# A change to a kernel

A Trainium2 kernel in raw Bass. Each change is traced through the code before it is run; then its result is given, and at the end why.

## The inputs

From the reference program:

~~~python
kernel_name = 'mk_gnn_ffn_d1_gnn_r32_57d9bd'
~~~

The reference program's inputs, by name, type and shape:

~~~text
x: float32 [3125, 256]
src: int32 [53125]
dst: int32 [53125]
edge_type_16: int32 [53125]
edge_weight1: float32 [53125, 1]
L0_gnn_weight: float32 [16, 256, 256]
L0_ffn_Wr: float32 [256, 8]
L0_ffn_br: float32 [8]
L0_ffn_W1: float32 [8, 256, 512]
L0_ffn_b1: float32 [8, 512]
L0_ffn_W2: float32 [8, 512, 256]
L0_ffn_b2: float32 [8, 256]
L0_ffn_gamma: float32 [256]
L0_ffn_beta: float32 [256]
~~~

## The kernel

This version passes the check below. Parts that the changes do not touch are left out, as marked.

~~~python
import numpy as np
import concourse.bass as bass
from concourse import mybir
from contextlib import ExitStack
F32 = mybir.dt.float32
F32R = mybir.dt.float32r
I32 = mybir.dt.int32
U32 = mybir.dt.uint32
ALU = mybir.AluOpType
ACT = mybir.ActivationFunctionType
AX = mybir.AxisListType
P = 128
N_NODES, D = 3125, 256
N_RELS = 16
N_EDGES = 53125
N_EXPERTS, D_FF, TOP_K = 8, 512, 2
LN_EPS = 1e-5
CAPACITY = float(-(-N_NODES * 5 // (4 * N_EXPERTS)))
KH = D // P
NT = -(-N_NODES // P)
LAST = N_NODES - (NT - 1) * P
TROW = N_RELS * D
NCG = TROW // 512
CHUNK = 512
NCH = -(-N_EDGES // CHUNK)
CT = CHUNK // P
TAIL = N_EDGES - (NCH - 1) * CHUNK
SLOTS = 4
WIN = 64
# ... lines 30 to 35 stand in the diff
NQ = TOP_K * NF
NU = NQ // 2
# ... lines 38 to 43 stand in the diff
    table = nc.dram_tensor("table", [NT * P * N_RELS, D], F32, kind="Internal").ap()
    table_tiles = table.rearrange("(t p r) d -> t p (r d)", p=P, r=N_RELS)
    ctx = ExitStack()
    with ctx:
        base = [16512]
        def region(nbytes):
            at = base[0]
# ... lines 51 to 53 left out
        def at(name, shape, dtype, offset):
            return nc.alloc_sbuf_tensor_at(name, shape, dtype, offset=offset)
        def sb(name, shape, dtype=F32):
            return at(name, shape, dtype, region(4 * int(np.prod(shape[1:]))))
        def sem(name):
            return ctx.enter_context(nc.semaphore(name))
        x = sb("x", [P, NT, D])
        acc = sb("acc", [P, KH, ACOLS])
        ident = sb("ident", [P, P])
        minus_half = sb("minus_half", [P, LG])
        eps = sb("eps", [P, LG])
        gamma = sb("gamma", [P, D])
        beta = sb("beta", [P, D])
        wr = sb("wr", [P, KH, N_EXPERTS])
        b1t = sb("b1t", [P, N_EXPERTS * NF])
        b1s = sb("b1s", [P, NQ])
        stat = sb("stat", [P, LG, 6])
# ... lines 71 to 79 stand in the diff
        iota = sb("iota", [P, WIN])
        idx_col = sb("idx_col", [P, NCH, CT], I32)
        norm_col = sb("norm_col", [P, NCH, CT])
        idx_now = sb("idx_now", [P, SLOTS, CT], I32)
        w0_row = sb("w0_row", [1, NCH + 1], I32)
# ... lines 85 to 91 stand in the diff
        r_big = region(65536)
        w_hi = at("w_hi", [P, NCG, KH, 512], F32R, r_big)
        w_lo = at("w_lo", [P, NCG, KH, 512], F32R, r_big + 32768)
        w1_hi = at("w1_hi", [P, TOP_K, KH, D_FF], F32R, r_big)
        w1_lo = at("w1_lo", [P, TOP_K, KH, D_FF], F32R, r_big + 8192)
        w2_hi = at("w2_hi", [P, NQ, D], F32R, r_big + 16384)
# ... lines 98 to 104 stand in the diff
        z = at("z", [P, 2, 2, D], F32, r_cols)
        r_sel = region(4096)
        sel = at("sel", [P, SLOTS, CT, WIN], F32, r_sel)
# ... lines 108 to 110 left out
        t_stage = at("t_stage", [P, 2, TROW], F32, r_stage)
        xl = at("xl", [P, 2 * NG, D], F32, r_stage)
        fb_iota = at("fb_iota", [P, NFB, FBW], F32, r_stage + 1600)
# ... lines 114 to 117 left out
        src_rows = at("src_rows", [NCH, CHUNK], I32, r_gather)
        rel_rows = at("rel_rows", [NCH, CHUNK], I32, r_gather + 2048)
        dst_rows = at("dst_rows", [NCH, CHUNK], I32, r_gather + 4096)
        norm_rows = at("norm_rows", [NCH, CHUNK], F32, r_gather + 6144)
# ... lines 122 to 127 left out
        b1_rows = sb("b1_rows", [N_EXPERTS * NF, P])
        w0_rows = sb("w0_rows", [NCH, 2])
        ones = sb("ones", [P, P])
        mean_sum = sb("mean_sum", [P, KH, NT])
# ... lines 132 to 136 left out
        w_cols = sb("w_cols", [P, TOP_K])
        b2c = sb("b2c", [P, D])
# ... lines 139 to 148 stand in the diff
        pool_step = sem("pool_step")
        consts_ready = sem("consts_ready")
        whi_ready, wlo_even, wlo_odd = sem("whi_ready"), sem("wlo_even"), sem("wlo_odd")
        stat_ready, mv_ready, rstd_ready, xn_ready = sem("stat_ready"), sem("mv_ready"), sem("rstd_ready"), sem("xn_ready")
        tp_ready, hthi_ready, htlo_ready = sem("tp_ready"), sem("hthi_ready"), sem("htlo_ready")
        mm_done, even_out, odd_out = sem("mm_done"), sem("even_out"), sem("odd_out")
        t_written = [sem("t_written0"), sem("t_written1")]
        edge_math, dve_meta, meta_tp, meta_copied = sem("edge_math"), sem("dve_meta"), sem("meta_tp"), sem("meta_copied")
        idx_copied, acc_zeroed = sem("idx_copied"), sem("acc_zeroed")
        idx_now_ready = sem("idx_now_ready")
        gathered = [sem(f"gathered{k}") for k in range(SLOTS)]
        sel_ready, chunk_summed, acc_added = sem("sel_ready"), sem("chunk_summed"), sem("acc_added")
# ... lines 161 to 166 stand in the diff
        mean_ready, logits_ready, route, exp_done = sem("mean_ready"), sem("logits_ready"), sem("route"), sem("exp_done")
        idx_ready = sem("idx_ready")
        w1_got = [sem(f"w1_got{e}") for e in range(TOP_K)]
        w2_got = [sem(f"w2_got{e}") for e in range(TOP_K)]
        b2_got = sem("b2_got")
        wts_ready, wcol_ps, wcol_ready, b2_ps, b2_ready = (
            sem("wts_ready"), sem("wcol_ps"), sem("wcol_ready"), sem("b2_ps"), sem("b2_ready"))
        b1_tp, b1t_ready, b1s_ready = sem("b1_tp"), sem("b1t_ready"), sem("b1s_ready")
# ... lines 175 to 180 left out
        rstd3_ready, zn_ready, o_ready = sem("rstd3_ready"), sem("zn_ready"), sem("o_ready")
        fin_step = sem("fin_step")
        out_written = [sem("out_written0"), sem("out_written1")]
        block = ctx.enter_context(nc.Block())
        def nop_waits(engine):
            engine.nop(nofuse=True)
        def flat(a):
            return a.rearrange("(c e) -> c e", e=CHUNK)
        @block.sync
# ... lines 190 to 201 stand in the diff
            sp.dma_start(x[full:LAST, NT - 1, :], x_in[(NT - 1) * P + full:N_NODES, :]).then_inc(x_in_sem, 16)
            def store_table(t, b):
# ... lines 204 to 213 stand in the diff
                sp.dma_start(w1_raw[:, k, :, :], w1_in.rearrange("e (h p) f -> e p h f", p=P)[e]
                             ).then_inc(w1_got[k], 16)
                sp.dma_start(w2_raw[:, k * NF:(k + 1) * NF, :], w2_in.rearrange("e (j p) d -> e p j d", p=P)[e]
                             ).then_inc(w2_got[k], 16)
                sp.dma_start(b2_pair[0:1, k, :], b2_in[bass.ds(e, 1), :]).then_inc(b2_got, 16)
            def store_out(gi, b, full_group):
                sp.wait_ge(o_ready, gi + 1)
# ... lines 221 to 233 left out
        def _(pool):
            steps = [0]
            def after(ins):
                steps[0] += 1
                ins.then_inc(pool_step, 1)
                pool.wait_ge(pool_step, steps[0])
            nc.gpsimd.memset(x[:, NT - 1, :], 0.0).then_inc(x_zeroed, 1)
            pool.wait_ge(x_zeroed, 1)
            lo = NCH // 32 * 32
# ... lines 243 to 252 left out
            def rstd_pool(var, out_ap, n, half, ready, step_at):
                nc.gpsimd.tensor_tensor(var_eps[:, 0:n], var, eps[:, 0:n], ALU.add).then_inc(pool_step, 1)
                pool.wait_ge(pool_step, step_at)
                nc.gpsimd.tensor_tensor(out_ap, var_eps[:, 0:n], half, ALU.pow).then_inc(ready, 1)
# ... lines 257 to 259 left out
            for c in range(1, NCG, 2):
                pool.wait_ge(w_in_sem[c], 16 * KH)
                pool.wait_ge(whi_ready, c + 1)
                nc.gpsimd.tensor_tensor(w_lo[:, c, :, :], w_raw[:, c, :, :], w_hi[:, c, :, :].bitcast(F32),
                                        ALU.subtract).then_inc(wlo_odd, 1)
            pool.wait_ge(mv_ready, 2)
            pool.wait_ge(rstd_ready, 1)
# ... lines 267 to 272 stand in the diff
            base_steps = steps[0]
            def rstd_tile(t, b):
# ... lines 275 to 283 left out
            nc.gpsimd.memset(acc[:], 0.0).then_inc(acc_zeroed, 1)
            pool.wait_ge(edges_in, 4 * 3 * 16)
            nc.gpsimd.tensor_copy(srcf_rows[:], src_rows[:])
            nc.gpsimd.tensor_copy(relf_rows[:], rel_rows[:])
# ... lines 288 to 294 stand in the diff
                nop_waits(pool)
                for j in range(CT):
# ... lines 297 to 306 left out
            for k in range(SLOTS):
                pool.wait_ge(gathered[k], 64 * (NCH // SLOTS))
            pool.wait_ge(chunk_summed, NCH + SLOTS)
            missed = pool.value_load(w0_row[0:1, NCH:NCH + 1], min_val=0, max_val=1)
            with pool.If(missed):
                with pool.Fori(0, NCH) as c:
                    pool.wait_ge(fb_summed, c * NFB)
                    nc.gpsimd.tensor_copy(idx_now[:, 0, :], idx_col[:, bass.ds(c, 1), :].rearrange("p a b -> p (a b)")
                                          ).then_inc(fb_step, 1)
# ... lines 316 to 340 stand in the diff
                                        ).then_inc(xlb_ready, 1)
            def rstd_out(gi, b, n, step_at):
# ... lines 343 to 345 left out
            def finish(gi, b, n):
# ... lines 347 to 349 left out
                bc = lambda a: a[:].unsqueeze(1).to_broadcast([P, n, D])
                nc.gpsimd.tensor_tensor(ob, zb, bc(gamma), ALU.mult).then_inc(fin_step, 1)
                pool.wait_ge(fin_step, gi * 2 + 1)
# ... lines 353 to 359 stand in the diff
                pool.wait_ge(w2hi_ready, k + 1)
                half = slice(k * NF, k * NF + NF)
                nc.gpsimd.tensor_tensor(w2_lo[:, half, :], w2_raw[:, half, :], w2_hi[:, half, :].bitcast(F32),
                                        ALU.subtract).then_inc(w2lo_ready, 1)
            pool.wait_ge(b2_ready, 1)
            pool.wait_ge(bc_in, 32)
            pool.wait_ge(xl_ready, NT)
            add_b2(0, 2)
            base_steps = steps[0]
# ... lines 369 to 383 left out
            step(12, 0)
            finish(12, 0, 1)
# ... lines 386 to 405 stand in the diff
            def evacuate(t, b, c):
                act.wait_ge(mm_done, t * NCG + (c + 1))
                nc.scalar.activation(t_stage[:, b, c * 512:(c + 1) * 512], bank[c % 4][:], ACT.Copy
                                     ).then_inc(even_out, 1)
            act.wait_ge(w_in_sem[0], 16 * KH)
            nc.scalar.activation(w_hi[:, 0, :, :], w_raw[:, 0, :, :], ACT.Copy).then_inc(whi_ready, 1)
            hi_part(0, 0)
# ... lines 413 to 434 stand in the diff
            act.wait_ge(meta_tp, 1)
            nc.scalar.activation(idx_col[:], tile_cols(5), ACT.Copy).then_inc(idx_copied, 1)
# ... lines 437 to 468 stand in the diff
            act.wait_ge(route, 10)
            nc.scalar.activation(rt[:, 8, :], rt[:, 6, :], ACT.Exp, bias=rt[:, 7, 0:1], accum_out=rt[:, 9, 0:1]
                                 ).then_inc(exp_done, 1)
            act.wait_ge(route, 14)
            nc.scalar.activation(rt[:, 13, 0:TOP_K], rt[:, 11, 0:TOP_K], ACT.Exp, bias=rt[:, 12, 0:1],
                                 accum_out=rt[:, 14, 0:1]).then_inc(exp_done, 1)
            act.wait_ge(idx_ready, 1)
            for k in range(TOP_K):
# ... lines 477 to 483 stand in the diff
            for k in range(TOP_K):
                act.wait_ge(w2s_ready, k + 1)
                half = slice(k * NF, k * NF + NF)
                nc.scalar.activation(w2_hi[:, half, :], w2_raw[:, half, :], ACT.Copy).then_inc(w2hi_ready, 1)
# ... lines 488 to 509 left out
        def _(dve):
# ... lines 511 to 514 left out
            def stats(t, b):
                nc.vector.bn_stats(stat[:, 0, :], x[:, bass.ds(t, 1), :].rearrange("p a d -> p (a d)")
                                   ).then_inc(stat_ready, 1)
                dve.wait_ge(stat_ready, t + 1)
                nop_waits(dve)
                nc.vector.bn_aggr(mv1[:, b, :], stat[:, 0, :]).then_inc(mv_ready, 1)
            def norm(t, b):
                dve.wait_ge(rstd_ready, t + 1)
                dve.wait_ge(tp_ready, t)
                nc.vector.tensor_scalar(xn[:], x[:, bass.ds(t, 1), :].rearrange("p a d -> p (a d)"),
                                        mv1[:, b, 0:1], rstd1[:, bass.ds(t, 1)],
                                        ALU.subtract, ALU.mult).then_inc(xn_ready, 1)
            def lo_part(t, b):
                dve.wait_ge(hthi_ready, t + 1)
                nc.vector.tensor_tensor(ht_lo[:, b, :], bank[4][:, 0:D], ht_hi[:, b, :].bitcast(F32), ALU.subtract
                                        ).then_inc(htlo_ready, 1)
            def evacuate(t, b, c):
                dve.wait_ge(mm_done, t * NCG + (c + 1))
                nc.vector.tensor_copy(t_stage[:, b, c * 512:(c + 1) * 512], bank[c % 4][:]).then_inc(odd_out, 1)
# ... lines 534 to 555 stand in the diff
                evacuate(t, b, 3)
                evacuate(t, b, 5)
# ... lines 558 to 566 stand in the diff
                ins.then_inc(dve_meta, 1)
                dve.wait_ge(dve_meta, meta[0])
            dve.wait_ge(edge_math, 1)
            after(nc.vector.tensor_reduce(w0_rows[:, 0:1], dstf_rows[:], AX.X, ALU.min))
            after(nc.vector.tensor_scalar(pos_rows[:], dstf_rows[:], w0_rows[:, 0:1], None, ALU.subtract))
            after(nc.vector.tensor_scalar(srcf_rows[:], dstf_rows[:], float(NO_NODE // 2), None, ALU.is_lt))
# ... lines 573 to 578 stand in the diff
            dve.wait_ge(meta_tp, 3)
            nc.vector.tensor_copy(rel_pos[:], tile_cols(6)).then_inc(meta_copied, 1)
            dve.wait_ge(meta_tp, 4)
            nc.vector.tensor_copy(dst_col[:], tile_cols(5)).then_inc(meta_copied, 1)
            dve.wait_ge(meta_tp, 5)
            nc.vector.tensor_copy(w0_row[:, 0:NCH], bank[4][0:1, 256:256 + NCH]).then_inc(meta_copied, 1)
            nc.vector.tensor_scalar(w0_row[:, NCH:NCH + 1], bank[4][0:1, 256 + NCH:257 + NCH], 0.5, None, ALU.is_gt
                                    ).then_inc(meta_copied, 1)
# ... lines 587 to 618 stand in the diff
                    dve.wait_ge(fb_added, done)
                    filled += n
                nc.vector.scalar_tensor_tensor(out=fb_norm[:], in0=rel_pos[:], scalar=float(WIN), in1=norm_col[:],
                                               op0=ALU.is_ge, op1=ALU.mult).then_inc(fb_added, 1)
                done += 1
                dve.wait_ge(fb_added, done)
                with dve.Fori(0, NCH) as c:
                    with dve.Fori(0, NFB) as w:
# ... lines 627 to 633 left out
                        for h in range(KH):
                            cols = acc[:, h, bass.ds(w * FBW, FBW)]
# ... lines 636 to 683 stand in the diff
            dve.wait_ge(logits_ready, 1)
            dve.wait_ge(consts_in, 48)
            routed(V.tensor_tensor(rt[:, 0, :], bank[5][0:1, 0:N_EXPERTS], br[:], ALU.add))
# ... lines 687 to 779 left out
            step(12, 0)
            norm_out(12, 0, 1)
        @block.tensor
        def _(pe):
            pe.sem_inc(chunk_summed, SLOTS)
            pe.sem_inc(acc_tp, 2)
            pe.sem_inc(ffn2_done, 2)
            mm = nc.tensor.matmul
            def split_product(out_ap, a_hi, a_lo, b_hi, b_lo, first, last):
                mm(out_ap, a_lo, b_hi, start=first, stop=False)
                mm(out_ap, a_hi, b_lo, start=False, stop=False)
                return mm(out_ap, a_hi, b_hi, start=False, stop=last)
            def transposes(t, ready, src, bank_ap, done):
                pe.wait_ge(ready, t + 1)
                for h in range(KH):
                    last = nc.tensor.transpose(bank_ap[:, h * P:(h + 1) * P], src[:, h * P:(h + 1) * P], ident[:])
                last.then_inc(done, 1)
            def tile_a(t, b, last=False):
                pe.wait_ge(htlo_ready, t + 1)
                for c in range(NCG):
                    if c == NCG // 2 and not last:
                        transposes(t + 1, xn_ready, xn, bank[4], tp_ready)
                    pe.wait_ge(wlo_even if c % 2 == 0 else wlo_odd, c // 2 + 1)
                    pe.wait_ge(even_out if c % 2 == 0 else odd_out, t * (NCG // 2) + (c // 2 + 1))
                    for kh in range(KH):
                        rows = slice(kh * P, (kh + 1) * P)
                        done = split_product(bank[c % 4][:], ht_hi[:, b, rows], ht_lo[:, b, rows],
                                             w_hi[:, c, kh, :], w_lo[:, c, kh, :], kh == 0, kh == KH - 1)
                    done.then_inc(mm_done, 1)
# ... lines 809 to 814 left out
            def to_columns(rows, b, done):
                for j in range(CT):
                    last = nc.tensor.transpose(bank[b][:, j * NCH:(j + 1) * NCH], rows[:, j * P:(j + 1) * P],
                                               ident[0:NCH, 0:NCH])
                last.then_inc(done, 1)
# ... lines 820 to 826 stand in the diff
            pe.wait_ge(consts_ready, 1)
            mm(bank[4][0:1, 256:256 + NCH], w0_rows[:, 0:1], ident[0:NCH, 0:NCH], start=True, stop=True)
            mm(bank[4][0:1, 256 + NCH:257 + NCH], w0_rows[:, 1:2], ones[0:NCH, 0:1], start=True, stop=True
               ).then_inc(meta_tp, 1)
            pe.wait_ge(meta_copied, 5)
# ... lines 832 to 839 stand in the diff
                    for h in range(KH):
                        for j in range(CT):
# ... lines 842 to 849 stand in the diff
                        pe.wait_ge(fb_gathered, c * 64 + 64)
                        pe.wait_ge(fb_sel_ready, c * NFB + w + 1)
                        for h in range(KH):
                            for j in range(CT):
# ... lines 854 to 875 stand in the diff
                last = mm(bank[5][0:1, 0:N_EXPERTS], mean[:, h:h + 1], wr[:, h, :], start=h == 0, stop=h == KH - 1)
            last.then_inc(logits_ready, 1)
            pe.wait_ge(wts_ready, TOP_K)
            mm(bank[5][:, 16:16 + TOP_K], ones[0:1, :], rt[:, 15, 0:TOP_K], start=True, stop=True).then_inc(wcol_ps, 1)
# ... lines 880 to 897 left out
            def ffn2(gi, b, n):
                pe.wait_ge(glo_ready, gi * NU + (NU + 2))
                for s in range(n):
                    pe.wait_ge(z_ready, gi * 2 + (s + 1))
                    for q in range(NQ):
                        rows = slice(s * P, (s + 1) * P)
# ... lines 904 to 933 left out
~~~

## The check

Each version is built for the chip and then run in the instruction-level simulator with its race detector on. The run must end, and the outputs must be finite and agree with the reference within bounds. A version can fail by a data race, a semaphore race, a deadlock, NaN or inf, wrong values, a read of memory that it has not written, or a refusal by the build. The simulator fills memory that was never written with NaN and refuses most reads of bytes that still belong to an earlier tile.

## Change 1, to the kernel above

~~~diff
--- before.py
+++ after.py
@@ -30,6 +30,8 @@
 NO_NODE = 1 << 20
 FBW = 400
 NFB = -(-NT * P // FBW)
+NIT = NCH // SLOTS
+LAG = 3
 TG = 2 * P
 NG = -(-NT * P // TG)
 NF = D_FF // P
@@ -38,6 +40,7 @@
 ACOLS = NG * TG
 LG = 5
 NLG = NT // LG
+NEWTON = 11
 assert NT % 2 == 1 and NT == NLG * LG and NCH % SLOTS == 0 and NG == 13
 def gnn_ffn(nc, x_in, src_in, dst_in, rel_in, norm_in, w_in, wr_in, br_in, w1_in, b1_in, w2_in, b2_in,
             gamma_in, beta_in, out):
@@ -71,9 +74,10 @@
         mv1 = sb("mv1", [P, 2, 2])
         var_eps = sb("var_eps", [P, LG])
         rstd1 = sb("rstd1", [P, NT])
-        mv2 = sb("mv2", [P, NT, 2])
-        rstd2 = sb("rstd2", [P, NT])
-        mv2_now = sb("mv2_now", [P, LG, 2])
+        mv2 = sb("mv2", [P, 2])
+        root = sb("root", [P, 3])
+        thr_i = sb("thr_i", [NCH, 2], I32)
+        thr = sb("thr", [NCH, 2])
         mv3 = sb("mv3", [P, 2, 2, 2])
         rstd3 = sb("rstd3", [P, 2 * NG])
         iota_i = sb("iota_i", [P, WIN], I32)
@@ -85,7 +89,7 @@
         xn = sb("xn", [P, D])
         ht_hi = sb("ht_hi", [P, 2, D], F32R)
         ht_lo = sb("ht_lo", [P, 2, D], F32R)
-        acc_stage = sb("acc_stage", [P, 3, D])
+        acc_stage = sb("acc_stage", [P, D])
         xs_hi = sb("xs_hi", [P, 2, KH, TG], F32R)
         xs_lo = sb("xs_lo", [P, 2, KH, TG], F32R)
         g = sb("g", [P, 2, 2, TG])
@@ -98,7 +102,6 @@
         w2_lo = at("w2_lo", [P, NQ, D], F32R, r_big + 24576)
         g_hi = at("g_hi", [P, 2, NQ, TG], F32R, r_big + 32768)
         g_lo = at("g_lo", [P, 2, NQ, TG], F32R, r_big + 49152)
-        xn_group = at("xn_group", [P, LG, D], F32, r_big)
         r_cols = region(4096)
         rel_pos = at("rel_pos", [P, NCH, CT], F32, r_cols)
         dst_col = at("dst_col", [P, NCH, CT], F32, r_cols + 1664)
@@ -139,10 +142,8 @@
         br = sb("br", [1, N_EXPERTS])
         pos_rows = at("pos_rows", [NCH, CHUNK], F32, r_gather + 2048)
         miss_rows = at("miss_rows", [NCH, CHUNK], F32, r_gather)
-        RING = [0, 1, 0, 1, 2]
         bank = [ctx.enter_context(nc.psum_tensor(f"bank{i}", [P, 512], F32)) for i in range(8)]
-        ACC_BANKS, XL_BANKS = [bank[0], bank[1], bank[5]], [bank[2], bank[3], bank[6]]
-        x0_in, x_in_sem, edges_in, consts_in = sem("x0_in"), sem("x_in"), sem("edges_in"), sem("consts_in")
+        x0_in, x12_in, x_in_sem, edges_in, consts_in = sem("x0_in"), sem("x12_in"), sem("x_in"), sem("edges_in"), sem("consts_in")
         bc_in = sem("bc_in")
         w_in_sem = [sem(f"w_in{c}") for c in range(NCG)]
         x_zeroed, rows_filled, ident_ready = sem("x_zeroed"), sem("rows_filled"), sem("ident_ready")
@@ -161,6 +162,8 @@
         fb_step, fb_sel_ready, fb_summed, fb_added, fb_gathered = (
             sem("fb_step"), sem("fb_sel_ready"), sem("fb_summed"), sem("fb_added"), sem("fb_gathered"))
         acc_final = sem("acc_final")
+        newton = sem("newton")
+        xn2_ready = sem("xn2_ready")
         staged, acc_tp, x1_ready = sem("staged"), sem("acc_tp"), sem("x1_ready")
         stat2_ready, mv2_ready, rstd2_ready = sem("stat2_ready"), sem("mv2_ready"), sem("rstd2_ready")
         xng_ready, xl_tp, xlt_ready, xl_ready = sem("xng_ready"), sem("xl_tp"), sem("xlt_ready"), sem("xl_ready")
@@ -190,12 +193,15 @@
         def _(sp):
             sp.dma_start(x[:, 0, :], x_in[0:P, :]).then_inc(x0_in, 16)
             for c in range(NCG):
+                if c == NCG // 2:
+                    sp.dma_start(x[:, 1:3, :], x_in[P:3 * P, :].rearrange("(t p) d -> p t d", p=P)).then_inc(x12_in, 16)
                 for kh in range(KH):
                     sp.dma_start(w_raw[:, c, kh, :].rearrange("p (r o) -> p r o", r=2),
                                  w_in[2 * c:2 * c + 2, kh * P:(kh + 1) * P, :].rearrange("r p o -> p r o")
                                  ).then_inc(w_in_sem[c], 16)
-            sp.dma_start(x[:, 1:NT - 1, :],
-                         x_in[P:(NT - 1) * P, :].rearrange("(t p) d -> p t d", p=P)).then_inc(x_in_sem, 16)
+            sp.wait_ge(w_in_sem[NCG - 1], 16 * KH)
+            sp.dma_start(x[:, 3:NT - 1, :],
+                         x_in[3 * P:(NT - 1) * P, :].rearrange("(t p) d -> p t d", p=P)).then_inc(x_in_sem, 16)
             sp.wait_ge(x_zeroed, 1)
             full = LAST // 16 * 16
             sp.dma_start(x[0:full, NT - 1, :], x_in[(NT - 1) * P:(NT - 1) * P + full, :]).then_inc(x_in_sem, 16)
@@ -204,10 +210,16 @@
                 sp.wait_ge(even_out, NCG // 2 * (t + 1) + 2)
                 sp.wait_ge(odd_out, NCG // 2 * (t + 1) + 2)
                 sp.dma_start(table_tiles[t], t_stage[:, b, :]).then_inc(t_written[b], 16)
+            def store_table_in_parts(t, b):
+                for n in range(NCG // 2):
+                    sp.wait_ge(even_out, NCG // 2 * t + n + 3)
+                    sp.wait_ge(odd_out, NCG // 2 * t + n + 3)
+                    part = slice(n * 1024, (n + 1) * 1024)
+                    sp.dma_start(table_tiles[t][:, part], t_stage[:, b, part]).then_inc(t_written[b], 16)
             with sp.Fori(0, NT // 2) as i:
                 for b in range(2):
                     store_table(2 * i + b, b)
-            store_table(NT - 1, 0)
+            store_table_in_parts(NT - 1, 0)
             sp.wait_ge(idx_ready, 1)
             for k in range(TOP_K):
                 e = sp.value_load(top_i[0:1, k:k + 1], min_val=0, max_val=N_EXPERTS - 1)
@@ -267,6 +279,7 @@
             steps[0] += 1
             rstd_pool(mv1[:, 1, 1:2], rstd1[:, 1:2], 1, minus_half[:, 0:1], rstd_ready, steps[0])
             nc.gpsimd.memset(ones[:], 1.0)
+            nc.gpsimd.iota(thr_i[:, 0:1], [[0, 1]], base=0, channel_multiplier=1)
             nc.gpsimd.iota(iota_i[:], [[1, WIN]], base=0, channel_multiplier=0).then_inc(consts_ready, 1)
             pool.wait_ge(consts_ready, 1)
             nc.gpsimd.tensor_copy(iota[:], iota_i[:]).then_inc(consts_ready, 1)
@@ -288,7 +301,7 @@
             after(nc.gpsimd.tensor_copy(dstf_rows[:], dst_rows[:]))
             after(nc.gpsimd.tensor_scalar(idxf_rows[:], srcf_rows[:], float(N_RELS), 0.0, ALU.mult, ALU.add))
             nc.gpsimd.tensor_tensor(idxf_rows[:], idxf_rows[:], relf_rows[:], ALU.add).then_inc(edge_math, 1)
-            pool.wait_ge(t_written[0], 16 * (NT // 2 + 1))
+            pool.wait_ge(t_written[0], 16 * (NT // 2 + NCG // 2))
             pool.wait_ge(t_written[1], 16 * (NT // 2))
             pool.wait_ge(meta_tp, 4)
             def gather(slot, signal):
@@ -316,25 +329,6 @@
                     pool.wait_ge(fb_step, c + 1)
                     gather(0, fb_gathered)
                     pool.wait_ge(fb_gathered, c * 64 + 64)
-            base_steps = steps[0]
-            def rstd_group(gi):
-                pool.wait_ge(mv2_ready, gi + 1)
-                pool.wait_ge(rstd2_ready, gi)
-                rstd_pool(mv2[:, bass.ds(gi * LG, LG), 1], rstd2[:, bass.ds(gi * LG, LG)], LG, minus_half[:],
-                          rstd2_ready, gi + (base_steps + 1))
-            def keep_xl(gi):
-                for j in range(LG):
-                    pool.wait_ge(xng_ready, gi * LG + j + 1)
-                    last = nc.gpsimd.tensor_copy(xl[:, bass.ds(gi * LG + j, 1), :].rearrange("p a b -> p (a b)"),
-                                                 xn_group[:, j, :])
-                    last.then_inc(xl_ready, 1)
-            pool.wait_ge(acc_final, 1)
-            rstd_group(0)
-            with pool.Fori(0, NLG - 1) as gi:
-                rstd_group(gi + 1)
-                keep_xl(gi)
-            keep_xl(NLG - 1)
-            steps[0] = base_steps + NLG
             def add_b2(gi, n):
                 cols = xl[:, bass.ds(gi * 2, n), :]
                 nc.gpsimd.tensor_tensor(cols, cols, b2c[:].unsqueeze(1).to_broadcast([P, n, D]), ALU.add
@@ -353,7 +347,7 @@
                 nc.gpsimd.tensor_tensor(ob, ob, bc(beta), ALU.add).then_inc(fin_step, 1)
                 pool.wait_ge(fin_step, gi * 2 + 2)
                 nc.gpsimd.tensor_tensor(ob, ob, x[:, bass.ds(gi * 2, n), :], ALU.add).then_inc(o_ready, 1)
-            pool.wait_ge(xlt_ready, KH * (NT + 2))
+            pool.wait_ge(xlt_ready, KH * NT)
             nc.gpsimd.tensor_copy(xs_hi[:, 0, :, :], acc[:, :, 0:TG]).then_inc(xshi_ready, 1)
             nc.gpsimd.tensor_copy(xs_hi[:, 1, :, :], acc[:, :, TG:2 * TG]).then_inc(xshi_ready, 1)
             for k in range(TOP_K):
@@ -386,20 +380,7 @@
         @block.scalar
         def _(act):
             act.sem_inc(even_out, 2)
-            act.sem_inc(xlt_ready, 2 * KH)
             act.sem_inc(gelu_done, NU)
-            act.wait_ge(rows_filled, 4)
-            for rows, src in ((src_rows, src_in), (rel_rows, rel_in), (dst_rows, dst_in),
-                              (norm_rows, norm_in.rearrange("e one -> (e one)"))):
-                lo, full = NCH // 32 * 32, NCH - 1
-                act.dma_start(rows[0:lo, :], flat(src[0:lo * CHUNK])).then_inc(edges_in, 16)
-                act.dma_start(rows[lo:full, :], flat(src[lo * CHUNK:full * CHUNK])).then_inc(edges_in, 16)
-                act.dma_start(rows[full:NCH, 0:TAIL], src[full * CHUNK:N_EDGES].unsqueeze(0)).then_inc(edges_in, 16)
-            act.dma_start(b1_rows[:], b1_in.rearrange("e (j p) -> (e j) p", p=P)).then_inc(consts_in, 16)
-            act.dma_start(wr[:], wr_in.rearrange("(h p) e -> p h e", p=P)).then_inc(consts_in, 16)
-            act.dma_start(br[:], br_in.unsqueeze(0)).then_inc(consts_in, 16)
-            act.dma_start(gamma[:], gamma_in.unsqueeze(0).to_broadcast([P, D])).then_inc(bc_in, 16)
-            act.dma_start(beta[:], beta_in.unsqueeze(0).to_broadcast([P, D])).then_inc(bc_in, 16)
             def hi_part(t, b):
                 act.wait_ge(tp_ready, t + 1)
                 nc.scalar.activation(ht_hi[:, b, :], bank[4][:, 0:D], ACT.Copy).then_inc(hthi_ready, 1)
@@ -413,22 +394,34 @@
             for c in range(1, NCG):
                 act.wait_ge(w_in_sem[c], 16 * KH)
                 nc.scalar.activation(w_hi[:, c, :, :], w_raw[:, c, :, :], ACT.Copy).then_inc(whi_ready, 1)
-            act.wait_ge(wlo_even, NCG // 2)
-            act.wait_ge(wlo_odd, NCG // 2)
+                if c in (3, 5, 7):
+                    evacuate(0, 0, c - 3)
+            hi_part(1, 1)
+            evacuate(0, 0, 6)
+            act.wait_ge(rows_filled, 4)
+            for rows, src in ((src_rows, src_in), (rel_rows, rel_in), (dst_rows, dst_in),
+                              (norm_rows, norm_in.rearrange("e one -> (e one)"))):
+                lo, full = NCH // 32 * 32, NCH - 1
+                act.dma_start(rows[0:lo, :], flat(src[0:lo * CHUNK])).then_inc(edges_in, 16)
+                act.dma_start(rows[lo:full, :], flat(src[lo * CHUNK:full * CHUNK])).then_inc(edges_in, 16)
+                act.dma_start(rows[full:NCH, 0:TAIL], src[full * CHUNK:N_EDGES].unsqueeze(0)).then_inc(edges_in, 16)
+            act.dma_start(b1_rows[:], b1_in.rearrange("e (j p) -> (e j) p", p=P)).then_inc(consts_in, 16)
+            act.dma_start(wr[:], wr_in.rearrange("(h p) e -> p h e", p=P)).then_inc(consts_in, 16)
+            act.dma_start(br[:], br_in.unsqueeze(0)).then_inc(consts_in, 16)
+            act.dma_start(gamma[:], gamma_in.unsqueeze(0).to_broadcast([P, D])).then_inc(bc_in, 16)
+            act.dma_start(beta[:], beta_in.unsqueeze(0).to_broadcast([P, D])).then_inc(bc_in, 16)
             def tile_a(t, b, last=False):
-                if isinstance(t, int):
-                    act.wait_ge(t_written[b], 16 * (t // 2))
-                else:
-                    act.wait_ge(t_written[b], t * 8 - 8 * b)
+                act.wait_ge(t_written[b], t * 8 - 8 * b)
                 evacuate(t, b, 0)
                 evacuate(t, b, 2)
                 if not last:
                     hi_part(t + 1, 1 - b)
                 evacuate(t, b, 4)
                 evacuate(t, b, 6)
-            with act.Fori(0, NT // 2) as i:
-                for b in range(2):
-                    tile_a(2 * i + b, b)
+            with act.Fori(0, (NT - 3) // 2) as i:
+                tile_a(2 * i + 1, 1)
+                tile_a(2 * i + 2, 0)
+            tile_a(NT - 2, 1)
             tile_a(NT - 1, 0, last=True)
             def tile_cols(b):
                 return bank[b][:, 0:CT * NCH].rearrange("p (j c) -> p c j", j=CT)
@@ -437,32 +430,46 @@
             act.wait_ge(meta_tp, 2)
             nc.scalar.activation(norm_col[:], tile_cols(7), ACT.Copy).then_inc(meta_copied, 1)
             act.wait_ge(idx_copied, 1)
-            with act.Fori(0, NCH // SLOTS) as i:
+            def place_indices(i):
                 for k in range(SLOTS):
                     act.wait_ge(gathered[k], i * 64)
                     nc.scalar.activation(idx_now[:, k, :], idx_col[:, bass.ds(i * SLOTS + k, 1), :].rearrange(
                         "p a b -> p (a b)"), ACT.Copy).then_inc(idx_now_ready, 1)
+            def stage(t):
+                act.wait_ge(acc_tp, t)
+                nc.scalar.activation(acc_stage[:].rearrange("p (h n) -> p h n", h=KH),
+                                     acc[:, :, bass.ds(t * P, P)], ACT.Copy).then_inc(staged, 1)
+            def keep(t):
+                act.wait_ge(xn2_ready, t + 1)
+                nc.scalar.activation(xl[:, bass.ds(t, 1), :].rearrange("p a d -> p (a d)"), xn[:], ACT.Copy
+                                     ).then_inc(xl_ready, 1)
+                act.wait_ge(xl_tp, t + 1)
+                for h in range(KH):
+                    nc.scalar.activation(acc[:, h, bass.ds(t * P, P)], bank[3][:, h * P:(h + 1) * P], ACT.Copy,
+                                         accum_out=mean_sum[:, h, bass.ds(t, 1)]).then_inc(xlt_ready, 1)
+            act.wait_ge(meta_copied, 5)
+            general = act.value_load(w0_row[0:1, NCH:NCH + 1], min_val=0, max_val=1)
+            with act.If(general):
+                with act.Fori(0, NIT) as i:
+                    place_indices(i)
+                act.wait_ge(acc_final, 1)
+                with act.Fori(0, NT) as t:
+                    stage(t)
+                    keep(t)
+            with act.Else():
+                with act.Fori(0, LAG) as i:
+                    place_indices(i)
+                with act.Fori(0, NIT - LAG) as t:
+                    place_indices(t + LAG)
+                    act.wait_ge(acc_added, t * SLOTS + (LAG * SLOTS + 2))
+                    stage(t)
+                    keep(t)
+                act.wait_ge(acc_added, NCH + 2)
+                for t in range(NIT - LAG, NT):
+                    stage(t)
+                    keep(t)
             act.wait_ge(b1_tp, 1)
             nc.scalar.activation(b1t[:], bank[4][:, 0:N_EXPERTS * NF], ACT.Copy).then_inc(b1t_ready, 1)
-            def stage(t, s):
-                act.wait_ge(acc_tp, t + 1)
-                nc.scalar.activation(acc_stage[:, s, :].rearrange("p (h n) -> p h n", h=KH),
-                                     acc[:, :, bass.ds(t * P, P)], ACT.Copy).then_inc(staged, 1)
-            def transposed(t, j):
-                act.wait_ge(xl_tp, t + 1)
-                for h in range(KH):
-                    nc.scalar.activation(acc[:, h, bass.ds(t * P, P)], XL_BANKS[RING[j]][:, h * P:(h + 1) * P], ACT.Copy,
-                                         accum_out=mean_sum[:, h, bass.ds(t, 1)]).then_inc(xlt_ready, 1)
-            act.wait_ge(acc_final, 1)
-            for j in range(LG):
-                stage(j, RING[j])
-            with act.Fori(0, NLG - 1) as gi:
-                for j in range(LG):
-                    stage(gi * LG + (LG + j), RING[j])
-                for j in range(LG):
-                    transposed(gi * LG + j, j)
-            for j in range(LG):
-                transposed((NLG - 1) * LG + j, j)
             act.wait_ge(route, 3)
             nc.scalar.activation(rt[:, 2, :], rt[:, 0, :], ACT.Exp, bias=rt[:, 1, 0:1], accum_out=rt[:, 3, 0:1]
                                  ).then_inc(exp_done, 1)
@@ -477,7 +484,6 @@
                 e = act.value_load(top_i[0:1, k:k + 1], min_val=0, max_val=N_EXPERTS - 1)
                 nc.scalar.activation(b1s[:, k * NF:(k + 1) * NF], b1t[:, bass.ds(e * NF, NF)], ACT.Copy
                                      ).then_inc(b1s_ready, 1)
-            act.wait_ge(xl_ready, NT)
             for k in range(TOP_K):
                 act.wait_ge(w1_got[k], 16)
                 nc.scalar.activation(w1_hi[:, k, :, :], w1_raw[:, k, :, :], ACT.Copy).then_inc(w1hi_ready, 1)
@@ -534,22 +540,29 @@
             dve.wait_ge(x0_in, 16)
             stats(0, 0)
             norm(0, 0)
-            for n, c in enumerate(range(0, NCG, 2)):
+            def w_low(c):
                 dve.wait_ge(w_in_sem[c], 16 * KH)
                 dve.wait_ge(whi_ready, c + 1)
                 nc.vector.tensor_tensor(w_lo[:, c, :, :], w_raw[:, c, :, :], w_hi[:, c, :, :].bitcast(F32),
                                         ALU.subtract).then_inc(wlo_even, 1)
-                if n == 0:
-                    lo_part(0, 0)
+            w_low(0)
+            lo_part(0, 0)
+            w_low(2)
+            w_low(4)
+            evacuate(0, 0, 1)
+            w_low(6)
+            dve.wait_ge(x12_in, 16)
+            stats(1, 1)
+            evacuate(0, 0, 3)
+            norm(1, 1)
+            evacuate(0, 0, 5)
+            lo_part(1, 1)
+            evacuate(0, 0, 7)
             dve.wait_ge(x_in_sem, 48)
-            dve.wait_ge(wlo_odd, NCG // 2)
             def tile_a(t, b, last=False):
                 if not last:
                     stats(t + 1, 1 - b)
-                if isinstance(t, int):
-                    dve.wait_ge(t_written[b], 16 * (t // 2))
-                else:
-                    dve.wait_ge(t_written[b], t * 8 - 8 * b)
+                dve.wait_ge(t_written[b], t * 8 - 8 * b)
                 evacuate(t, b, 1)
                 if not last:
                     norm(t + 1, 1 - b)
@@ -558,9 +571,10 @@
                 if not last:
                     lo_part(t + 1, 1 - b)
                 evacuate(t, b, 7)
-            with dve.Fori(0, NT // 2) as i:
-                for b in range(2):
-                    tile_a(2 * i + b, b)
+            with dve.Fori(0, (NT - 3) // 2) as i:
+                tile_a(2 * i + 1, 1)
+                tile_a(2 * i + 2, 0)
+            tile_a(NT - 2, 1)
             meta = [0]
             def after(ins):
                 meta[0] += 1
@@ -573,6 +587,13 @@
             after(nc.vector.scalar_tensor_tensor(out=miss_rows[:], in0=pos_rows[:], scalar=float(WIN),
                                                  in1=srcf_rows[:], op0=ALU.is_ge, op1=ALU.mult))
             after(nc.vector.tensor_reduce(w0_rows[:, 1:2], miss_rows[:], AX.X, ALU.max))
+            dve.wait_ge(consts_ready, 1)
+            after(nc.vector.tensor_scalar(thr_i[:, 1:2], thr_i[:, 0:1], SLOTS.bit_length() - 1, None,
+                                          ALU.arith_shift_right))
+            after(nc.vector.tensor_scalar(thr[:, 0:1], thr_i[:, 1:2], float(P), float(P * (1 - LAG)), ALU.mult,
+                                          ALU.add))
+            after(nc.vector.tensor_tensor(thr[:, 1:2], w0_rows[:, 0:1], thr[:, 0:1], ALU.is_lt))
+            after(nc.vector.tensor_tensor(w0_rows[:, 1:2], w0_rows[:, 1:2], thr[:, 1:2], ALU.max))
             tile_a(NT - 1, 0, last=True)
             def tile_cols(b):
                 return bank[b][:, 0:CT * NCH].rearrange("p (j c) -> p c j", j=CT)
@@ -587,32 +608,66 @@
             dve.wait_ge(meta_copied, 5)
             dve.wait_ge(consts_ready, 2)
             dve.wait_ge(acc_zeroed, 1)
-            with dve.Fori(0, NCH // SLOTS) as i:
+            def weigh(i):
                 for k in range(SLOTS):
                     c = bass.ds(i * SLOTS + k, 1)
                     for j in range(CT):
                         last = nc.vector.tensor_scalar(sel[:, k, j, :], iota[:], rel_pos[:, c, j], norm_col[:, c, j],
                                                        ALU.is_equal, ALU.mult)
                     last.then_inc(sel_ready, 1)
+            def add_chunk(i, k):
+                w0 = dve.value_load(w0_row[0:1, bass.ds(i * SLOTS + k, 1)], min_val=0, max_val=N_NODES - 1)
+                dve.wait_ge(chunk_summed, i * SLOTS + (SLOTS + k + 1))
+                dve.wait_ge(acc_added, i * SLOTS + (k + 2))
+                window = acc[:, :, bass.ds(w0, WIN)]
+                nc.vector.tensor_tensor(window, window, bank[6 + k % 2][:, 0:KH * WIN].rearrange(
+                    "p (h w) -> p h w", h=KH), ALU.add).then_inc(acc_added, 1)
+            def chunks(i):
+                weigh(i)
                 for k in range(SLOTS):
-                    w0 = dve.value_load(w0_row[0:1, bass.ds(i * SLOTS + k, 1)], min_val=0, max_val=N_NODES - 1)
-                    dve.wait_ge(chunk_summed, i * SLOTS + (SLOTS + k + 1))
-                    dve.wait_ge(acc_added, i * SLOTS + (k + 2))
-                    window = acc[:, :, bass.ds(w0, WIN)]
-                    nc.vector.tensor_tensor(window, window, bank[6 + k % 2][:, 0:KH * WIN].rearrange(
-                        "p (h w) -> p h w", h=KH), ALU.add).then_inc(acc_added, 1)
-            dve.wait_ge(acc_added, NCH + 2)
-            missed = dve.value_load(w0_row[0:1, NCH:NCH + 1], min_val=0, max_val=1)
-            with dve.If(missed):
-                dve.wait_ge(t_written[0], 16 * (NT // 2 + 1))
+                    add_chunk(i, k)
+            def add_messages(t):
+                dve.wait_ge(acc_tp, t + 1)
+                tile = x[:, bass.ds(t, 1), :].rearrange("p a d -> p (a d)")
+                nc.vector.tensor_tensor(tile, tile, bank[5][:, 0:D], ALU.add).then_inc(x1_ready, 1)
+                dve.wait_ge(x1_ready, t + 1)
+                nop_waits(dve)
+                nc.vector.bn_stats(stat[:, 0, :], tile).then_inc(stat2_ready, 1)
+                dve.wait_ge(stat2_ready, t * 2 + 1)
+                nop_waits(dve)
+                nc.vector.bn_aggr(mv2[:], stat[:, 0, :]).then_inc(stat2_ready, 1)
+            def normalise(t):
+                dve.wait_ge(stat2_ready, t * 2 + 2)
+                n = [0]
+                def then(ins):
+                    n[0] += 1
+                    ins.then_inc(newton, 1)
+                    dve.wait_ge(newton, t * NEWTON + n[0])
+                ve, y, m = root[:, 0:1], root[:, 1:2], root[:, 2:3]
+                then(nc.vector.tensor_scalar(ve, mv2[:, 1:2], LN_EPS, None, ALU.add))
+                then(nc.vector.tensor_scalar(y.bitcast(I32), ve.bitcast(I32), -0.5, 1597463007.0, ALU.mult, ALU.add))
+                for _ in range(3):
+                    then(nc.vector.tensor_tensor(m, y, y, ALU.mult))
+                    then(nc.vector.scalar_tensor_tensor(out=m, in0=m, scalar=-0.5, in1=ve, op0=ALU.mult, op1=ALU.mult))
+                    then(nc.vector.scalar_tensor_tensor(out=y, in0=m, scalar=1.5, in1=y, op0=ALU.add, op1=ALU.mult))
+                assert n[0] == NEWTON
+                dve.wait_ge(xl_tp, t)
+                dve.wait_ge(xl_ready, t)
+                nc.vector.tensor_scalar(xn[:], x[:, bass.ds(t, 1), :].rearrange("p a d -> p (a d)"),
+                                        mv2[:, 0:1], y, ALU.subtract, ALU.mult).then_inc(xn2_ready, 1)
+            general = dve.value_load(w0_row[0:1, NCH:NCH + 1], min_val=0, max_val=1)
+            with dve.If(general):
+                with dve.Fori(0, NIT) as i:
+                    chunks(i)
+                dve.wait_ge(acc_added, NCH + 2)
+                dve.wait_ge(t_written[0], 16 * (NT // 2 + NCG // 2))
                 dve.wait_ge(t_written[1], 16 * (NT // 2))
-                nc.vector.tensor_copy(fb_iota[:, 0, 0:WIN], iota[:]).then_inc(fb_added, 1)
-                done = 1
+                line = fb_iota[:].rearrange("p a b -> p (a b)")
+                nc.vector.tensor_copy(line[:, 0:WIN], iota[:]).then_inc(fb_added, 1)
+                done, filled = 1, WIN
                 dve.wait_ge(fb_added, done)
-                filled = WIN
                 while filled < NFB * FBW:
                     n = min(filled, NFB * FBW - filled)
-                    line = fb_iota[:].rearrange("p a b -> p (a b)")
                     nc.vector.tensor_scalar(line[:, filled:filled + n], line[:, 0:n], float(filled), None, ALU.add
                                             ).then_inc(fb_added, 1)
                     done += 1
@@ -636,48 +691,30 @@
                             nc.vector.tensor_tensor(cols, cols, bank[6 + h][:, 0:FBW], ALU.add
                                                     ).then_inc(fb_added, 1)
                         dve.wait_ge(fb_added, s * KH + (done + KH))
-            dve.drain().then_inc(acc_final, 1)
-            def add_messages(t, j):
-                dve.wait_ge(acc_tp, t + 1 + 2)
-                tile = x[:, bass.ds(t, 1), :].rearrange("p a d -> p (a d)")
-                nc.vector.tensor_tensor(tile, tile, ACC_BANKS[RING[j]][:, 0:D], ALU.add).then_inc(x1_ready, 1)
-                dve.wait_ge(x1_ready, t + 1)
-                nop_waits(dve)
-                nc.vector.bn_stats(stat[:, j, :], tile).then_inc(stat2_ready, 1)
-            def aggregate(gi):
-                dve.wait_ge(stat2_ready, gi * (2 * LG) + LG)
-                nop_waits(dve)
-                for j in range(LG):
-                    nc.vector.bn_aggr(mv2_now[:, j, :], stat[:, j, :]).then_inc(stat2_ready, 1)
-                dve.wait_ge(stat2_ready, gi * (2 * LG) + 2 * LG)
-                nc.vector.tensor_copy(mv2[:, bass.ds(gi * LG, LG), :], mv2_now[:]).then_inc(mv2_ready, 1)
-            def normalise(gi):
-                dve.wait_ge(rstd2_ready, gi + 1)
-                for j in range(LG):
-                    t = gi * LG + j
-                    nc.vector.tensor_scalar(xn_group[:, j, :], x[:, bass.ds(t, 1), :].rearrange("p a d -> p (a d)"),
-                                            mv2[:, bass.ds(t, 1), 0], rstd2[:, bass.ds(t, 1)],
-                                            ALU.subtract, ALU.mult).then_inc(xng_ready, 1)
-            def normalise_loop(gi):
-                dve.wait_ge(xl_ready, gi * LG)
-                dve.wait_ge(xl_tp, gi * LG)
-                normalise(gi)
-            for j in range(LG):
-                add_messages(j, j)
-            aggregate(0)
-            with dve.Fori(0, NLG - 1) as gi:
-                for j in range(LG):
-                    add_messages(gi * LG + (LG + j), j)
-                aggregate(gi + 1)
-                normalise_loop(gi)
-            normalise_loop(NLG - 1)
+                dve.drain().then_inc(acc_final, 1)
+                with dve.Fori(0, NT) as t:
+                    add_messages(t)
+                    normalise(t)
+            with dve.Else():
+                with dve.Fori(0, LAG) as i:
+                    chunks(i)
+                with dve.Fori(0, NIT - LAG) as t:
+                    weigh(t + LAG)
+                    add_messages(t)
+                    add_chunk(t + LAG, 0)
+                    normalise(t)
+                    for k in range(1, SLOTS):
+                        add_chunk(t + LAG, k)
+                for t in range(NIT - LAG, NT):
+                    add_messages(t)
+                    normalise(t)
             n_route = [0]
             def routed(ins):
                 n_route[0] += 1
                 ins.then_inc(route, 1)
                 dve.wait_ge(route, n_route[0])
             V = nc.vector
-            dve.wait_ge(xlt_ready, KH * (NT + 2))
+            dve.wait_ge(xlt_ready, KH * NT)
             V.tensor_reduce(mean[:], mean_sum[:], AX.X, ALU.add).then_inc(mean_ready, 1)
             dve.wait_ge(mean_ready, 1)
             V.tensor_scalar(mean[:], mean[:], 1.0 / N_NODES, None, ALU.mult).then_inc(mean_ready, 1)
@@ -820,7 +857,7 @@
             pe.wait_ge(edge_math, 1)
             to_columns(idxf_rows, 5, meta_tp)
             to_columns(norm_rows, 7, meta_tp)
-            pe.wait_ge(dve_meta, 5)
+            pe.wait_ge(dve_meta, 9)
             to_columns(pos_rows, 6, meta_tp)
             pe.wait_ge(idx_copied, 1)
             to_columns(dstf_rows, 5, meta_tp)
@@ -832,8 +869,8 @@
             pe.wait_ge(consts_in, 48)
             nc.tensor.transpose(bank[4][:, 0:N_EXPERTS * NF], b1_rows[:],
                                 ident[0:N_EXPERTS * NF, 0:N_EXPERTS * NF]).then_inc(b1_tp, 1)
-            with pe.Fori(0, NCH // SLOTS) as i:
-                for k in range(SLOTS):
+            def sum_chunks(i, ks):
+                for k in ks:
                     pe.wait_ge(sel_ready, i * SLOTS + (k + 1))
                     pe.wait_ge(acc_added, i * SLOTS + (k + 1))
                     pe.wait_ge(gathered[k], i * 64 + 64)
@@ -842,8 +879,16 @@
                             last = mm(bank[6 + k % 2][:, h * WIN:(h + 1) * WIN], gath[:, k, j, h * P:(h + 1) * P],
                                       sel[:, k, j, :], start=j == 0, stop=j == CT - 1)
                     last.then_inc(chunk_summed, 1)
-            missed = pe.value_load(w0_row[0:1, NCH:NCH + 1], min_val=0, max_val=1)
-            with pe.If(missed):
+            def acc_tile(t):
+                pe.wait_ge(x1_ready, t)
+                transposes(t, staged, acc_stage, bank[5], acc_tp)
+            def xl_tile(t):
+                pe.wait_ge(xlt_ready, t * KH)
+                transposes(t, xn2_ready, xn, bank[3], xl_tp)
+            general = pe.value_load(w0_row[0:1, NCH:NCH + 1], min_val=0, max_val=1)
+            with pe.If(general):
+                with pe.Fori(0, NIT) as i:
+                    sum_chunks(i, range(SLOTS))
                 pe.wait_ge(acc_added, NCH + 2)
                 with pe.Fori(0, NCH) as c:
                     with pe.Fori(0, NFB) as w:
@@ -854,22 +899,22 @@
                                 last = mm(bank[6 + h][:, 0:FBW], gath[:, 0, j, h * P:(h + 1) * P], fb_sel[:, j, :],
                                           start=j == 0, stop=j == CT - 1)
                         last.then_inc(fb_summed, 1)
-            def acc_tile(t, j):
-                if not isinstance(t, int) or t >= 2:
-                    pe.wait_ge(x1_ready, t - 1)
-                transposes(t, staged, acc_stage[:, RING[j], :], ACC_BANKS[RING[j]], acc_tp)
-            def xl_tile(t, j):
-                pe.wait_ge(xlt_ready, t * KH + KH)
-                transposes(t, xng_ready, xn_group[:, j, :], XL_BANKS[RING[j]], xl_tp)
-            for j in range(LG):
-                acc_tile(j, j)
-            with pe.Fori(0, NLG - 1) as gi:
-                for j in range(LG):
-                    acc_tile(gi * LG + (LG + j), j)
-                for j in range(LG):
-                    xl_tile(gi * LG + j, j)
-            for j in range(LG):
-                xl_tile((NLG - 1) * LG + j, j)
+                with pe.Fori(0, NT) as t:
+                    acc_tile(t)
+                    xl_tile(t)
+            with pe.Else():
+                with pe.Fori(0, LAG) as i:
+                    sum_chunks(i, range(SLOTS))
+                with pe.Fori(0, NIT - LAG) as t:
+                    sum_chunks(t + LAG, (0,))
+                    acc_tile(t)
+                    sum_chunks(t + LAG, (1,))
+                    sum_chunks(t + LAG, (2,))
+                    xl_tile(t)
+                    sum_chunks(t + LAG, (3,))
+                for t in range(NIT - LAG, NT):
+                    acc_tile(t)
+                    xl_tile(t)
             pe.wait_ge(mean_ready, 2)
             pe.wait_ge(b1t_ready, 1)
             for h in range(KH):
~~~

### Trace

1. The diff in order:
   - Constants: NIT = 104/4 = 26, LAG = 3, NEWTON = 11.
   - SBUF: `mv2` shrinks, `root`, `thr_i` and `thr` are new, `acc_stage` goes from three slots to one, `xn_group` goes.
   - The ring banks go. `x12_in`, `newton` and `xn2_ready` are new semaphores.
   - SP: x is loaded in parts, and the last table tile is stored in four parts.
   - Pool: adds an iota for `thr_i`, takes a new `t_written[0]` count, loses `rstd_group` and `keep_xl`, and waits `xlt_ready` at `KH * NT`.
   - ACT: the `sem_inc(xlt_ready, 2 * KH)` goes, edge DMAs move later, tile 0 is evacuated between weight casts, and If/Else holds `place_indices`, `stage` and `keep`.
   - DVE: tile 0 is interleaved, the `thr` test is added, `add_messages` and `normalise` run per tile, with If/Else.
   - PE: waits `dve_meta` 9, then `acc_tile` on bank 5 and `xl_tile` on bank 3, with If/Else.

2. Tile 0 start: can it deadlock? PE at c = 4 needs `xn_ready` 2, so `norm(1,1)`, so `rstd_ready` 2 from Pool, after Pool's odd `w_lo` loop, which needs `whi_ready` 8. ACT casts c = 1..7 and stops only for evacuations 0 and 2 before cast 7. These need `mm_done` 1 and 3, which need `wlo_even` 2 and `wlo_odd` 1. DVE gives `w_low(0)` and `w_low(2)`, and Pool's c = 1 needs only `whi_ready` 2. ACT's evacuation of bank chunk 4 follows cast 7. DVE runs `evacuate(0, 0, 3)` before `norm(1, 1)` and needs `mm_done` 4, which precedes the c = 4 transpose. No cycle.

3. Table stores. For t = 24, part n waits `even_out` 96 + n + 3. With 2 initial increments, evacuation n of that tile gives 96 + n + 1 + 2, an exact match. `t_written[0]` gets 12 stores of even tiles 0..22 plus 4 parts, and Pool waits 16 × (12 + 4). Tile 24's wait before writing `t_stage` slot 0 is 24 × 8 = 192 = 12 × 16, right. Tile 1 waits 0 and tile 2 waits 16, right.

4. The miss test. For chunk c, `thr` = 128·(c >> 2) + 128·(1 − 3) = 128·(c//4 − 2). `dve_meta` gets 5 earlier increments plus 4, so PE's 9 covers them. Otherwise-branch chunks in group t + 3 then have w0 ≥ 128·(t + 1), above tile t's columns [128t, 128t + 128). So ACT's `stage(t)` and `keep(t)` on `acc` do not meet the DVE windows of group t + 3. Its wait `t * SLOTS + (LAG * SLOTS + 2)` is 14 at t = 0: 12 adds plus the initial 2 that the +2 in `add_chunk`'s own wait implies. Closed.

5. Initial increments. The old code had semaphores primed around this pipeline. ACT's `act.sem_inc(xlt_ready, 2 * KH)` is removed, and its waiters follow: `KH * (NT + 2)` becomes `KH * NT`, and PE waits `t * KH`. Is `acc_tp` treated alike? The old DVE wait was `dve.wait_ge(acc_tp, t + 1 + 2)`. The new one is `dve.wait_ge(acc_tp, t + 1)`. The tensor block opens with `pe.sem_inc(acc_tp, 2)`. That line lies between the hunk ending near old line 683 and the hunk at 820. The offsets (684 to 721, and 820 to 857) both equal 37, so no hunk touches it. It stays, and `acc_tp` starts at 2.

6. Trip t = 0 of the Else branch. DVE runs `chunks(0..2)`, then `weigh(3)`, then `add_messages(0)`. Its wait is `acc_tp` ≥ 1 and the value is 2 already, so it passes. It reads `bank[5][:, 0:D]` into x tile 0. PE at that point runs `sum_chunks(3, (0,))`, which needs the selections `weigh(3)` has just made, and then `acc_tile(0)`: `wait_ge(x1_ready, 0)`, `staged` ≥ 1, transposes into bank 5. Does any other wait put the DVE read after this? `chunk_summed` last waited by DVE was for chunk 11, before `acc_tile(0)` on PE. `sel_ready` and `acc_added` run from DVE to PE, the wrong way. Nothing orders the write before the read. The reverse order is absent as well: `x1_ready` ≥ 0 lets PE write without waiting for that read. A PE write and a DVE read of bank 5 are unordered, in the same columns and quadrants.

7. Trip t = 1. DVE waits for 2, and the initial value again is enough. Its `add_chunk(3, 1)` has waited for chunk 13, which PE sums after `acc_tile(0)`, so tile 0's transpose is in the bank, but `acc_tile(1)` is not ordered. PE asks `x1_ready` ≥ 1, met by tile 0's add. Middle trip t = 10: the count is 12 when tile 9 is transposed, and the wait is for 11, so the read can take tile 9's values or overlap tile 10's write. Tail t = 24: the wait is 25, met once 23 tiles are transposed. The fault holds on every trip.

8. Does the If branch avoid it? There, after `acc_final`, `add_messages(0)` again waits for `acc_tp` ≥ 1. ACT stages tile 0 only after `acc_final`, which DVE sends immediately before, so PE's transpose is concurrent with the read. Same fault. The data's choice of branch does not matter.

9. What would the stale read hold? Bank 5 was last filled by `to_columns(dstf_rows, 5)`, 4 × 104 = 416 columns on 128 partitions, so columns 0..255 are written and finite. It is not an uninitialised read. The Trainium skill's PSUM page says that TensorE writing and VectorE reading the same bank and quadrant together raises a collision and needs semaphore protection by bank; here the semaphore's count gives none.

10. Other users. ACT's `stage(t)` waits `acc_tp` ≥ t, which also passes early, but `keep(t-1)` has waited `xl_tp` ≥ t, and PE issues `xl_tile(t-1)` after `acc_tile(t-1)`. Matmuls complete in program order, so the single `acc_stage` is safe. `xn` is rewritten after `xl_tp` ≥ t and `xl_ready` ≥ t, so both its readers are done. Bank 3 is rewritten after `xlt_ready` ≥ t·KH. NEWTON counts 2 + 9 = 11. These close.

11. Forecast. Steps 5 to 8 give the deciding fault: the retained `pe.sem_inc(acc_tp, 2)` makes `dve.wait_ge(acc_tp, t + 1)` empty, so DVE reads bank 5 unordered with PE's transpose. Wrong sums would follow too, but the race detector meets the unordered pair first. No earlier deadlock or build refusal was found in the printed lines.

Verdict before the run: it fails with a data race (chance of passing: 4 in 100).

### Result

The version failed with a data race.

~~~text
PsumBankConflict: PSUM bank conflict (core 0): DVE READ(bank5) and the earlier PE WRITE(bank5) both use PSUM bank 5, partitions 0-31, and nothing orders them: the earlier instruction is PE instruction #1375 and engine DVE is only synchronized with PE instructions through #1365.
Prior Instruction I-3362 :  PE Matmult out=[dt.float32@bank5_set+128:[[512, 128], [1, 128]]] in=[dt.float32@ident_51_set:[[128, 128], [1, 128]], dt.float32@acc_stage_78_set+128:[[256, 128], [1, 128]]] start_tensor_calc=True stop_tensor_calc=True is_transpose=True tile_size=(128, 128) tile_position=(0, 0)  update:S[acc_tp]++1
Current Instruction I-2338 : DVE TensorTensor out=[dt.float32@x_49_set:R[DVE_tmp_2343][[6400, 128], [1, 256]]] in=[dt.float32@x_49_set:R[DVE_tmp_2343][[6400, 128], [1, 256]], dt.float32@bank5_set:[[512, 128], [1, 256]]] op=AluOpType.add  update:S[x1_ready]++1
~~~

## Trying a fix

Step 5 found it: `pe.sem_inc(acc_tp, 2)` survives. I-2338 is the DVE add of bank5, synchronized only through PE #1365; I-3362 is PE #1375, the second half of `acc_tile`, with `acc_tp`++1. The count must start at zero; dropping the priming also makes ACT's `stage` wait exact.

~~~diff
--- before.py
+++ after.py
@@ -820,5 +820,4 @@
         def _(pe):
             pe.sem_inc(chunk_summed, SLOTS)
-            pe.sem_inc(acc_tp, 2)
             pe.sem_inc(ffn2_done, 2)
             mm = nc.tensor.matmul
~~~

With `acc_tp` at zero, DVE's wait for t + 1 requires tile t's transposes, and ACT's wait for t requires tile t - 1's, so trip 0 still starts. `staged` follows adds already made, and `x1_ready` protects the next bank 5 write, so no cycle appears in either branch. The remaining risks are a left-out waiter that counts the old priming of `xlt_ready`, and a later fault in the new normalisation that this race hid. Chance of passing: 85 in 100.

The patched version passed the check.

The pass confirms, in the simulator, that deleting the priming line orders the read on the branch the data took; the patched version was not run on a chip. The patch cures the fault: DVE's wait now needs tile t's own transposes. It adds no other order and gives up no part of the change. The printed lines show no other place to mend. The branch not taken remains argued from the code.

## Why change 1 failed

The rule that decides the case comes from the code and the Trainium skill's PSUM page: a TensorE write and a VectorE read of one bank and quadrant must be ordered by a semaphore. Before change 1, `dve.wait_ge(acc_tp, t + 1 + 2)` counted the two initial increments and so kept this order. On a chip, an overlap raises a collision error and returns wrong data, and an early read takes the bank's previous contents. A run on a chip could therefore go wrong (not run).

The trace in hindsight. The forecast before the first run was right, and steps 5 and 6 decided it. Recounted: `acc_tp` is 12 after ten tiles, so t = 10's wait for 11 is met early. 2 + 23 = 25 meets t = 24's wait. 5 + 4 = 9 matches `pe.wait_ge(dve_meta, 9)`. The offsets in step 5 both equal 37, and the patch, which found the line in the failing version, confirms that it stood there. The patched version's pass supports the closures in steps 2, 3, 4 and 10 for the simulator, on the branch that the test's data took. It does not test step 10's argument that `acc_stage` is safe although ACT's wait passes early, because the patch makes that wait exact. The message does not show step 8's If branch. Step 11's wrong sums remain not run.

To carry over. When a pipeline change removes the offset from a wait on a semaphore that starts above zero, check that the initial `sem_inc` goes with it. Otherwise the wait passes that many increments early and no longer orders the access behind it after its producer.
